# A change to a kernel

A Trainium2 kernel in raw Bass. Each change is traced through the code before it is run; then its result is given, and at the end why.

## The inputs

The reference program's inputs, by name, type and shape:

~~~text
L0_attn_x: float32 [4, 1024, 128]
L0_attn_Wq: float32 [128, 128]
L0_attn_bq: float32 [128]
L0_attn_Wk: float32 [128, 128]
L0_attn_bk: float32 [128]
L0_attn_Wv: float32 [128, 128]
L0_attn_bv: float32 [128]
L0_attn_Wo: float32 [128, 128]
L0_attn_bo: float32 [128]
L0_ffn_centroids: float32 [8, 128]
L0_ffn_ln_g: float32 [8, 128]
L0_ffn_ln_b: float32 [8, 128]
L0_ffn_W1: float32 [8, 128, 512]
L0_ffn_b1: float32 [8, 512]
L0_ffn_W2: float32 [8, 512, 128]
L0_ffn_b2: float32 [8, 128]
L1_attn_Wq: float32 [128, 1024]
L1_attn_Wk: float32 [128, 1024]
L1_attn_Wv: float32 [128, 1024]
L1_attn_Wproj: float32 [1024, 128]
L1_attn_q_rms_w: float32 [64]
L1_attn_k_rms_w: float32 [64]
L1_attn_omega: float32 [16]
L1_attn_u: float32 [16, 64]
L1_ffn_w1_w: float32 [512, 128]
L1_ffn_w1_s: float32 [512]
L1_ffn_w2_w: float32 [512, 128]
L1_ffn_w2_s: float32 [512]
L1_ffn_h1_w: float32 [512, 512]
L1_ffn_h1_s: float32 [512]
L1_ffn_h2_w: float32 [512, 512]
L1_ffn_h2_s: float32 [512]
L1_ffn_w3_w: float32 [128, 512]
L1_ffn_w3_s: float32 [128]
~~~

## The kernel

This version passes the check below. Parts that the changes do not touch are left out, as marked.

~~~python
from contextlib import ExitStack
from itertools import chain
import numpy as np
import concourse.bass as bass
from concourse import mybir
from concourse.alu_op_type import AluOpType as ALU
ACT = mybir.ActivationFunctionType
AX = mybir.AxisListType
F32 = mybir.dt.float32
F32R = mybir.dt.float32r
BF16 = mybir.dt.bfloat16
I32, U32 = mybir.dt.int32, mybir.dt.uint32
P = 128
BANK = 512
CHUNK = 512
TILES = CHUNK // P
# ... lines 17 to 20 left out
LOWEST = -3e38
def barrier(nc):
    nc.all_engine_barrier()
def early(nc, const, name):
    const["early"].append(nc.alloc_semaphore(name))
    return const["early"][-1]
# ... lines 27 to 48 stand in the diff
        order += [("max", k)] if k < TOTAL else []
        order += [("exp", k - LEAD)] if k >= LEAD else []
    at = {x: n for n, x in enumerate(order)}
    turns = [("max", 0)]
    for g in range(GROUPS + 1):
        turns += [("out", g - 1, 1)] if g > 0 else []
        turns += [("out", g, 0)] if g < GROUPS else []
        turns += [("max", g + 1)] if g + 1 < GROUPS else []
    turn_at = {x: n for n, x in enumerate(turns)}
    chunks = B * seq // CHUNK
    products = [("x", 0), ("x", 1), ("q", 0), ("k", 0), ("q", 1), ("k", 1), ("v", 0), ("x", 2), ("v", 1)]
    for c in range(2, chunks):
        products += [("q", c), ("k", c)] + ([("x", c + 1)] if c + 1 < chunks else []) + [("v", c)]
    product_at = {x: n for n, x in enumerate(products)}
    EARLY, NPROD, COL = 17, len(products), dim + 1
    scale = float(1.0 / np.sqrt(np.float32(dim)))
# ... lines 65 to 76 stand in the diff
            taken[0] += int(np.prod(shape[1:]))
            assert taken[0] <= NB * H * P
            return nc.alloc_sbuf_tensor_at(f"p0{n}", shape, dt, offset=place)
# ... lines 80 to 90 stand in the diff
        loaded1, loaded2 = [sem("loaded10"), sem("loaded11")], [sem("loaded20"), sem("loaded21")]
# ... lines 92 to 98 stand in the diff
        product, xT_full, high_full, low_full, v_full = sem("product"), sem("xT_full"), sem("high_full"), sem("low_full"), sem("v_full")
        stored = [sem("stored0"), sem("stored1")]
        def product_bank(n):
# ... lines 102 to 126 stand in the diff
        def store(c):
            for n, name in enumerate(("q0", "k0")):
                nc.sync.wait_ge(low_full, 2 * c + n + 1)
                for r, part in enumerate((high, low)):
                    nc.sync.dma_start(scr[name][r, :, c * CHUNK:(c + 1) * CHUNK], part[c % 2][:, n, :].bitcast(F32)).then_inc(stored[c % 2], 16)
# ... lines 132 to 147 stand in the diff
                    sp.wait_ge(cleared, 2)
                    load_first(sp, 1)
                if c == 5:
                    sp.wait_ge(cleared, 3)
# ... lines 152 to 159 stand in the diff
                if 0 < g and g + 1 < GROUPS:
                    sp.wait_ge(s2_full, NU * g)
# ... lines 162 to 186 stand in the diff
        def tensor_program():
            pe = nc.tensor
            def drained(n):
                kind, c = products[n]
                if kind == "x":
                    pe.wait_ge(xT_full, c + 1)
                elif kind == "v":
                    pe.wait_ge(v_full, c + 1)
                else:
                    pe.wait_ge(low_full, 2 * c + "qk".index(kind) + 1)
            def project(n):
                kind, c = products[n]
                bank = product_bank(n)
# ... lines 200 to 203 left out
                if kind == "x":
                    if c in X_PARTS:
                        pe.wait_ge(x_in[X_PARTS.index(c)], 16)
# ... lines 207 to 213 left out
                else:
# ... lines 215 to 218 left out
                    end = pe.matmul(bank, {"q": wq, "k": wk}[kind][:, :], xT[c % 2][:, :], start=True, stop=True)
                end.then_inc(product, 1)
            def room(x):
                n = at[x] - RING
                if n >= 0:
                    kind, k = order[n]
                    if kind == "max":
# ... lines 226 to 274 stand in the diff
                if n >= 0:
                    if turns[n][0] == "max":
                        pe.wait_ge(neg_full, turns[n][1] + 1)
                    else:
                        pe.wait_ge(y_full, 2 * turns[n][1] + turns[n][2] + 1)
# ... lines 280 to 286 stand in the diff
                for t in range(TILES):
                    end = pe.transpose(T[:, t * P:(t + 1) * P], oT[c][:, t * P:(t + 1) * P], const["ident"][:, :])
                end.then_inc(t_full, 1)
            pe.wait_ge(const["id_in"], 16)
            for n in range(EARLY):
# ... lines 292 to 299 stand in the diff
                    project(EARLY + k)
                elif EARLY + k == NPROD:
                    drained(NPROD - 2)
                    drained(NPROD - 1)
                if k % NU == 1 and NU < k <= TOTAL + 1:
                    turn_maxima(k // NU - 1)
                if k < LEAD:
                    continue
                g, u = divmod(k - LEAD, NU)
                if g < GROUPS:
                    scores(k - LEAD)
                if u in after:
                    for r in after[u][0] if g > 0 else ():
# ... lines 313 to 354 stand in the diff
                view = T.rearrange("p (t h w) -> p t h w", h=H, w=WIDE)
                b, m = divmod(g, per)
                dve.wait_ge(t_full, turn_at["out", g, c] + 1)
                if n > 0:
                    dve.wait_ge(y_full, n)
                dve.reciprocal(rec[:, :, :], view[:, :, :, dim]).then_inc(r_full, 1)
                dve.wait_ge(r_full, n + 1)
                to = y0[:, b * IT + c * TILES:b * IT + (c + 1) * TILES, m * H * dim:(m + 1) * H * dim].rearrange("p t (h d) -> p t h d", d=dim)
                dve.tensor_tensor(to, view[:, :, :, 0:dim], rec[:, :, :].unsqueeze(3).to_broadcast([P, TILES, H, dim]), ALU.mult).then_inc(y_full, 1)
            def drain(n):
                kind, c = products[n]
                if kind == "v":
                    if c == 0:
                        dve.wait_ge(v_in, 32)
                        dve.wait_ge(ones_set, 2)
                    dve.wait_ge(product, n + 1)
                    to = V[:, c * TILES:(c + 1) * TILES, 0:heads * COL].rearrange("p t (h d) -> p t h d", d=COL)[:, :, :, 0:dim]
                    dve.tensor_tensor(to, product_bank(n).rearrange("p (t h d) -> p t h d", h=heads, d=dim),
                                      bv[:, :].rearrange("p (h d) -> p h d", d=dim).unsqueeze(1).to_broadcast([P, TILES, heads, dim]), ALU.add).then_inc(v_full, 1)
                elif kind != "x":
                    i = "qk".index(kind)
# ... lines 376 to 382 stand in the diff
                drain(n)
            set_constants()
            for n in range(4, EARLY - 1):
                drain(n)
# ... lines 387 to 393 stand in the diff
                    drain(EARLY - 1 + k)
                if k % NU == NU - 1 and k < TOTAL:
                    gather(k // NU)
                if k % NU == 2 and NU < k <= TOTAL + 2:
                    negate(k // NU - 1)
# ... lines 399 to 407 stand in the diff
            def exponentials(q):
                g, u = divmod(q, NU)
# ... lines 410 to 423 stand in the diff
            def drain(n):
                kind, c = products[n]
                if kind == "v":
                    return
                act.wait_ge(product, n + 1)
                if kind == "x":
                    if c > 1:
                        act.wait_ge(product, product_at["v", c - 2] + 1)
                    act.activation(xT[c % 2][:, :], product_bank(n), ACT.Copy).then_inc(xT_full, 1)
                    return
                i = "qk".index(kind)
                if c > 1:
                    act.wait_ge(stored[c % 2], 16 * 4 * (c // 2))
                act.activation(high[c % 2][:, i, :], product_bank(n), ACT.Identity, bias=(bq, bk)[i][:, 0:1]).then_inc(high_full, 1)
            for d, name in ((wq, "wq0"), (bq, "bq0"), (wk, "wk0"), (bk, "bk0")):
                act.dma_start(d[:, :], ins[name]).then_inc(w_in, 16)
            act.dma_start(wv[:, :], ins["wv0"]).then_inc(v_in, 16)
            act.dma_start(bv[:, :], ins["bv0"].partition_broadcast(P)).then_inc(v_in, 16)
            act.wait_ge(w_in, 64)
# ... lines 443 to 457 stand in the diff
        sync_program()
        pool_program()
        tensor_program()
        vector_program()
        scalar_program()
        barrier(nc)
def attend_and_finish(nc, ps, const, ins, scr, result, B, S, heads, dim, hidden):
    NB, NP, RING, NE, CH = 3, 8, 3, 4, S // BANK
    PAIRS = heads // 2
    G, IT = B * PAIRS, S // P
    EXT, ROW = dim, 68
    units = [(c, j) for c in range(CH) for j in range((c + 1) * TILES)]
    NU = len(units)
# ... lines 471 to 477 left out
    rows = [(h, t, j0, j1) for h in range(2) for t in range(IT) for j0, j1 in halves((t + 1) * P)]
    NM, TURN = len(rows), 2 * TILES
# ... lines 480 to 482 left out
    def jobs(g, u):
        x = g + 2 if u >= TURN else g + 1
        first = sum(share[TURN:u]) if u >= TURN else early + sum(share[:u])
# ... lines 486 to 498 left out
    at = {job: d for d, job in enumerate(order)}
    freed = [0]
    for kind, _, _ in order:
# ... lines 502 to 508 left out
    with ExitStack() as ctx:
        spot = {}
        def own(name, shape, dt=F32):
            spot[name] = -(-nc.sbuf_base // 32) * 32
            return sbuf(nc, ctx, f"a1{name}", shape, dt)
        def over(name, shape, place, offset=0):
            return nc.alloc_sbuf_tensor_at(f"f{name}", shape, F32, offset=spot[place] + 4 * offset)
        QA, KA, QB, KB = ([own(f"{n}{b}", [P, 2, S], F32R) for b in range(NB)] for n in ("QA", "KA", "QB", "KB"))
        FQ, FK = ([own(f"{n}{b}", [P, 2, S]) for b in range(2)] for n in ("FQ", "FK"))
        V = [own(f"V{b}", [P, IT, P]) for b in range(NB)]
        prob = [own(f"prob{r}", [P, 2, BANK]) for r in range(NP)]
# ... lines 520 to 523 left out
        ones = own("ones", [P, 32])
        mx, mx2 = own("mx", [P, 2, 2, IT]), own("mx2", [P, 2, 2, IT // 2])
        neg = own("neg", [2 * IT, 2, P], F32R)
# ... lines 527 to 529 left out
        SD = [ps[:, NE + r, :] for r in range(RING)]
        O = ps[:, NE + RING, :]
        sem = lambda n: nc.alloc_semaphore(f"a1_{n}")
        loaded_f = [sem(f"loaded_f{b}") for b in range(2)]
        loaded_e, loaded_v = ([sem(f"{n}{b}") for b in range(NB)] for n in ("loaded_e", "loaded_v"))
        rounded, lowered = sem("rounded"), sem("lowered")
        row_in = [sem(f"row_in{b}") for b in range(NB)]
# ... lines 537 to 541 left out
        max_full, c_in, c_set, k_set = sem("max_full"), sem("c_in"), sem("c_set"), sem("k_set")
# ... lines 543 to 546 left out
        def load_f(x, k):
# ... lines 548 to 552 left out
            buf, name = ((FK, "k1"), (FQ, "q1"))[which]
            nc.sync.dma_start(buf[b][r * dim:(r + 1) * dim, h, :], heads_of(x, name)[:, h, :]).then_inc(loaded_f[b], 16)
        def load_e(x):
            b, (n, m) = x % NB, divmod(x, PAIRS)
            if x >= NB:
                nc.sync.wait_ge(valued, unit(x - NB, NU - 1) + 1)
# ... lines 559 to 562 left out
            nc.sync.dma_start(V[b][:, :, :], scr["v1"][n * S:n * S + S, m * P:m * P + P].rearrange("(t p) n -> p t n", p=P)).then_inc(loaded_v[b], 16)
        def copy_high(x, k):
# ... lines 565 to 567 left out
            nc.sync.dma_start(narrow[x % NB][0:dim, h, :].bitcast(F32), wide[x % NB][r:r + dim, h, :].bitcast(F32)).then_inc(loaded_e[x % NB], 16)
        SPLIT, LOW, PARTS, N_E = 4, 4, 8, 5
        def store(x, c):
            n, m = divmod(x, PAIRS)
            nc.sync.wait_ge(o_kept, x * CH + c + 1)
            nc.sync.dma_start(scr["y1"][m * P:m * P + P, n * S + c * BANK:n * S + c * BANK + BANK], raw[x % 2][c][:, :]).then_inc(stored[x % 2][c], 16)
# ... lines 574 to 579 left out
        def den_of_batch(n):
            for r in range(2):
                nc.sync.wait_ge(den_out[r], 32 * (n + 1) * PAIRS // 2)
            nc.sync.dma_start(inverse[:, :], scr["den"][n].rearrange("h (a i) -> (h a) i", a=P // heads)).then_inc(den_in, 16)
        def rec_of_batch(n):
            nc.sync.wait_ge(inverted, n + 1)
            nc.sync.dma_start(scr["rec"][n].rearrange("h (a i) -> (h a) i", a=P // heads), inverse[:, :]).then_inc(rec_out, 16)
# ... lines 587 to 616 left out
        def tensor_program():
            pe = nc.tensor
            def job(d):
                kind, x, k = order[d]
                b, bank = x % NB, SD[d % RING]
                if d >= RING:
                    if order[d - RING][0] == "den":
                        pe.wait_ge(den_kept, order[d - RING][1] + 1)
                    else:
                        pe.wait_ge(job_free, freed[d - RING + 1])
                if kind == "max":
                    h, t, j0, j1 = rows[k]
                    if k == 0:
                        pe.wait_ge(loaded_e[b], (x // NB + 1) * 16 * N_E)
                        if x == 0:
                            pe.wait_ge(c_set, SETS)
# ... lines 633 to 702 left out
        def vector_program():
            dve = nc.vector
            def job(d):
                kind, x, k = order[d]
                bank = SD[d % RING]
# ... lines 708 to 715 left out
                        dve.tensor_tensor_reduce(bank[:, 0:w], bank[:, 0:w], const["mask_ij"][:, BANK - w:BANK], 1.0, LOWEST, ALU.add, ALU.max,
                                                 mx[:, x % 2, h, t:t + 1]).then_inc(job_free, 1)
# ... lines 718 to 730 left out
            def lower(x, k):
                which, h = k % 2, k // 2
                buf, wide, lines = (FK, KB, slice(dim, P)) if which == 0 else (FQ, QB, slice(0, dim))
# ... lines 734 to 761 left out
        def scalar_program():
# ... lines 763 to 776 left out
            def row(x):
# ... lines 778 to 784 left out
            def split(x, k):
                which, h = k % 2, k // 2
                buf, wide = ((FK, KB), (FQ, QB))[which]
# ... lines 788 to 808 left out
        def gpsimd_program():
            pool = nc.gpsimd
            for g in range(G):
                for u, (c, j) in enumerate(units):
# ... lines 813 to 817 left out
                    if j == 1:
                        if g > 1:
                            pool.wait_ge(job_full, at["den", g - 2, 0] + 1)
                        first = weights_of(g, u - 1)
# ... lines 822 to 844 left out
        ends = ("in", "out")
# ... lines 846 to 863 left out
        def load_rec(c):
            if c > 1:
                nc.sync.wait_ge(scaled, PAIRS * (c - 1))
            n, half = divmod(c * CHUNK, S)
            for h in range(2):
                rows = scr["rec"][n, :, half:half + CHUNK].rearrange("(m h) i -> h m i", h=2)[h]
                for q in range(2):
                    nc.sync.dma_start(rec[c % 2][q][h * dim:(h + 1) * dim, :, :], rows[4 * q:4 * q + 4].partition_broadcast(dim)).then_inc(rec_in[c % 2], 16)
        def load_x(c):
            if c > 1:
                nc.sync.wait_ge(joined, c - 1)
            nc.sync.dma_start(x[c % 2][:, :, :], scr["x2"][chunk(c), :].rearrange("(t p) d -> p t d", p=P)).then_inc(x_in[c % 2], 16)
# ... lines 876 to 1095 left out
def middle(nc, ps, const, ins, scr, y0, tokens, experts, hidden, heads, dim):
    FC, HD = hidden // P, heads * dim
    PAIRS, NTILE, steps = HD // P, tokens // P, tokens // CHUNK
    NT = NTILE + experts - 1
    RB, NX, NS = 3, 6, 4
    with ExitStack() as ctx:
        own = lambda n, shape, dt=F32: sbuf(nc, ctx, f"m{n}", shape, dt)
        sem = lambda n: nc.alloc_semaphore(f"m_{n}")
        wo, bo, cent = own("wo", [P, P]), own("bo", [P, P]), own("cent", [P, experts])
        iota, eps, eps2 = own("iota", [P, TILES, experts]), own("eps", [P, 1]), own("eps2", [P, 1])
        before, ones = own("before", [P, P], BF16), own("onesb", [P, P], BF16)
# ... lines 1107 to 1145 left out
        ident = const["ident"][:, :]
        tiles = lambda view: view.rearrange("p (t d) -> p t d", d=P)
        w_first, w_small, w_rest = sem("w_first"), sem("w_small"), sem("w_rest")
        first = [(wo[:, :], ins["wo0"]), (bo[:, :], ins["bo0"].partition_broadcast(P)), (cent[:, :], ins["cent"]),
# ... lines 1150 to 1153 left out
        rest = [(w2[:, :, :, :], ins["w2"]), (wq[:, :], ins["wq1"]), (wv[:, :], ins["wv1"])]
# ... lines 1155 to 1240 left out
        def vector_first():
# ... lines 1242 to 1289 left out
            def locate(c):
                dve.wait_ge(ranks, c + 1)
                rk = ps[:, 5, 0:TILES * experts].rearrange("p (t e) -> p t e", e=experts)
# ... lines 1293 to 1419 left out
        def sync_experts():
            sp = nc.sync
# ... lines 1422 to 1424 left out
            for n in range(NT):
                row = sp.value_load(info[0:1, 1, n:n + 1], min_val=0, max_val=experts * tokens + (NT - 1) * P)
# ... lines 1427 to 1486 left out
        def scalar_experts():
            act = nc.scalar
            for n in range(NT + 2):
# ... lines 1490 to 1495 left out
                if n > 1:
                    row = act.value_load(info[0:1, 1, n - 2:n - 1], min_val=0, max_val=experts * tokens + (NT - 1) * P)
# ... lines 1498 to 1501 left out
        t_full, xT_full, z_full, weighted, aug_kept = sem("t_full"), sem("xT_full"), sem("z_full"), sem("weighted"), sem("aug_kept")
# ... lines 1503 to 1525 left out
        at = {job: k for k, job in enumerate(line)}
        def sync_last():
            sp = nc.sync
# ... lines 1529 to 1562 left out
        def tensor_last():
            pe = nc.tensor
            def job(k):
                kind, a, b = line[k]
                bank = ps[:, 6 + k % 2, :]
# ... lines 1568 to 1621 left out
        def pair(n):
            return ps[:, 2 * (n % 3):2 * (n % 3) + 2, :].rearrange("p a n -> p (a n)")
        def vector_last():
# ... lines 1625 to 1648 left out
            def reduce(n):
# ... lines 1650 to 1653 left out
                dve.tensor_reduce(ss[i % 2][:, :], sq[i % 2][:, :].rearrange("p (h d) -> p h d", d=dim), axis=AX.X, op=ALU.add).then_inc(reduced, 1)
            def scale(n):
# ... lines 1656 to 1660 left out
                if i >= 3:
                    a = n // 3 * 3 + kind
                    old = [m for m in range(n) if kinds(m)[1] != WV][-3]
                    dve.wait_ge(t_full, at["half", old, 1] + 1)
# ... lines 1665 to 1667 left out
                dve.tensor_tensor(qk[i % 3][:, :].rearrange("p (h d) -> p h d", d=dim), pair(n).rearrange("p (h d) -> p h d", d=dim),
                                  ss[i % 2][:, :].unsqueeze(2).to_broadcast([P, heads, dim]), ALU.mult).then_inc(scaled, 1)
# ... lines 1670 to 1674 left out
            def gates_b(c):
# ... lines 1676 to 1684 left out
                if c > 0:
                    dve.wait_ge(t_full, at["aug", c - 1, 0] + 1)
# ... lines 1687 to 1711 left out
        def scalar_last():
# ... lines 1713 to 1716 left out
            def keep_x(c):
                act.wait_ge(t_full, at["xT", c, 0] + 1)
                if c > 1:
                    act.wait_ge(product, 12 * (c - 1))
                act.activation(xT[c % 2][:, :], ps[:, 6 + at["xT", c, 0] % 2, :], ACT.Copy).then_inc(xT_full, 1)
            def keep_z(c):
                act.wait_ge(t_full, at["gate", c, 0] + 1)
                if c > 1:
                    act.wait_ge(aug_full, c - 1)
                act.activation(z[c % 2][:, :, :].rearrange("p t h -> p (t h)"), ps[:, 6 + at["gate", c, 0] % 2, 0:TILES * heads], ACT.Copy).then_inc(z_full, 1)
            def square(n):
# ... lines 1728 to 1731 left out
                act.activation(sq[i % 2][:, :], pair(n), ACT.Square).then_inc(squared, 1)
            def root3(n):
                i = nth(n)
                act.wait_ge(reduced, i + 1)
                act.activation(ss[i % 2][:, :], ss[i % 2][:, :], ACT.Sqrt, scale=1.0 / dim, bias=eps[:, 0:1]).then_inc(rooted3, 1)
            def keep_v(n):
                tile, _ = kinds(n)
# ... lines 1739 to 1741 left out
                act.activation(v[tile % 2][:, :], pair(n), ACT.Copy).then_inc(v_full, 1)
            def weigh(n, half):
                tile, kind = kinds(n)
                view = ps[:, 6 + at["half", n, half] % 2, :].rearrange("p (m i) -> p m i", i=P)
                act.wait_ge(t_full, at["half", n, half] + 1)
                if half == 0 and tile > 1:
                    act.wait_ge(qk_out[tile % 2], 32 * (tile // 2))
                act.activation(qkT[tile % 2][:, kind, half * 4:half * 4 + 4, :], view, ACT.Copy, scale=(wqn, wkn)[kind][:, 0:1]).then_inc(weighted, 1)
            def soften(c):
                act.wait_ge(gated, 8 * c + 1)
                act.activation(zabs[:, :, :], zabs[:, :, :], ACT.Exp, scale=-1.0).then_inc(soft, 1)
                act.wait_ge(soft, 2 * c + 1)
                act.activation(zabs[:, :, :], zabs[:, :, :], ACT.Ln, bias=1.0).then_inc(soft, 1)
            def keep_aug(c):
                act.wait_ge(t_full, at["aug", c, 0] + 1)
                if c > 0:
                    act.wait_ge(g_out, 16 * c)
                act.activation(augT[:, :], ps[0:4 * heads, 6 + at["aug", c, 0] % 2, :], ACT.Copy).then_inc(aug_kept, 1)
# ... lines 1760 to 1803 left out
def build(nc, ins, result, B, S, upto=5):
    tokens = B * S
    H0, H1, DIM1 = 16, 16, 64
    D0 = P // H0
    ps = nc.alloc_psum_tensor("ps", [P, 8, BANK], F32)
    ZSTEP = 16 * P
    ZROWS = -(-(8 * tokens + (tokens // P + 7) * P) // ZSTEP) * ZSTEP
    def scratch(name, shape):
        return nc.dram_tensor(name, shape, F32, kind="Internal").ap()
    scr = {"q0": scratch("s_q0", [2, P, tokens]), "k0": scratch("s_k0", [2, P, tokens]),
           "x2": scratch("s_x2", [tokens, P]), "ku": scratch("s_ku", [H1, DIM1]),
           "q1": scratch("s_q1", [H1 * DIM1, tokens]), "k1": scratch("s_k1", [H1 * DIM1, tokens]),
           "v1": scratch("s_v1", [tokens, H1 * DIM1]), "g1": scratch("s_g1", [4 * H1, tokens]),
           "y1": scratch("s_y1", [H1 * DIM1, tokens]),
           "den": scratch("s_den", [B, H1, S]), "rec": scratch("s_rec", [B, H1, S]),
           "xs": scratch("s_xs", [ZROWS, P])}
    with ExitStack() as ctx:
        const = {n: sbuf(nc, ctx, f"c_{n}", s, d) for n, s, d in (
            ("ident", [P, P], F32), ("identb", [P, P], BF16), ("mask_ji_add", [P, P], BF16), ("mask_ij", [P, BANK], BF16),
            ("ones", [P, 1], F32))}
# ... lines 1824 to 1831 stand in the diff
        with front:
            y0 = sbuf(nc, front, "y0", [P, tokens // P, P])
            attention0(nc, ps, const, ins, scr, y0, B, H0, D0, S)
            middle(nc, ps, const, ins, scr, y0, tokens, 8, 512, H1, DIM1)
        if upto >= 4:
            attend_and_finish(nc, ps, const, ins, scr, result, B, S, H1, DIM1, 512)
def layout(a):
    f = np.float32
    x = a["L0_attn_x"]
    B, S, _ = x.shape
    E, _, F = a["L0_ffn_W1"].shape
# ... lines 1843 to 1867 left out
    o["sort"] = np.concatenate([P * np.arange(32, dtype=f), np.tril(np.ones((E, E), f)).reshape(-1), np.arange(n_list, dtype=f), P * np.arange(n_list, dtype=f)])
    o["ident"] = np.eye(P, dtype=f)
    upper = np.triu(np.ones((P, P), f), 1)
    o["mask_ij"] = upper * f(MASKED)
    o["mask_ji_add"] = upper.T * f(MASKED)
    pos = np.arange(S, dtype=f) - f(S // 2)
    q = np.zeros((P - POS, S), f)
    q[0] = q[1] = -pos
    q[2] = q[3] = 1.0
# ... lines 1877 to 1885 stand in the diff
    return o, B, S
def kernel(**inputs):
    import concourse.bacc as bacc
    from concourse.bass_utils import run_bass_kernel_spmd
    arrays, B, S = layout({k: np.asarray(v) for k, v in inputs.items()})
    nc = bacc.Bacc("TRN2", target_bir_lowering=False, num_devices=1)
    given, ins = {}, {}
    for name, a in arrays.items():
        given[f"in_{name}"] = np.ascontiguousarray(a)
        ins[name] = nc.dram_tensor(f"in_{name}", a.shape, mybir.dt.from_np(a.dtype), kind="ExternalInput").ap()
# ... lines 1896 to 1899 left out
~~~

## The check

Each version is built for the chip and then run in the instruction-level simulator with its race detector on. The run must end, and the outputs must be finite and agree with the reference within bounds. A version can fail by a data race, a semaphore race, a deadlock, NaN or inf, wrong values, a read of memory that it has not written, or a refusal by the build. The simulator fills memory that was never written with NaN and refuses most reads of bytes that still belong to an earlier tile. The race detector takes semaphore waits and drains, with what follows from them, as order. Queue order serves between TensorE's matmuls and transposes, except in the row-tile case below; on another engine it does not order a compute instruction's write after an earlier compute instruction's read, whatever the distance. It also counts as data races, when nothing orders them, two engines on one PSUM bank and 32-partition quadrant, reads included; two matmuls from different row tiles of one tiling mode into one bank and quadrant; and two Pool instructions in which different Q7 cores both read or both write the same 16 partitions, the cores being counted from each operand's start partition. A wait on an engine's compute instruction covers its earlier compute instructions. Most reads of SBUF or PSUM bytes last written under another tensor's name are refused, padding included.

## Change 1, to the kernel above

~~~diff
--- before.py
+++ after.py
@@ -27,22 +27,31 @@
 def sbuf(nc, ctx, name, shape, dt=F32):
     return ctx.enter_context(nc.sbuf_tensor(name, shape, dt))
 def attention0(nc, ps, const, ins, scr, y0, B, heads, dim, seq):
-    H, HALF = 4, 2
+    H, HALF, PAIR = 4, 2, 2
     IT, GROUPS, per = seq // P, B * heads // H, heads // H
-    POSROW, NEGROW = 3 * H * dim, 3 * H * dim + 2
+    FIRST, NEGROW, ROWS = 3, 2, 3 + 3 * PAIR * dim
+    base_of = lambda m: m * P // 2
     RING, WIDE, SLOT = 3, P // H, H * P
-    blocks1 = [(t, j) for t in range(IT) for j in range(t + 1)]
+    units1 = [((t, j), (t, j + 1)) for t in range(IT) for j in range(0, t, 2)] + [((t, t), (t + 2, t + 2)) for t in range(0, IT, 4)]
     rows = [(c, j) for c in range(HALF) for j in range((c + 1) * TILES)]
     begin = lambda c, j: max(j, c * TILES)
     blocks2 = [(c, j, t) for c, j in rows for t in range(begin(c, j), (c + 1) * TILES)]
+    units2 = []
+    for c in range(HALF):
+        units2 += [((c, j, t), (c, j, t + 1)) for j in range(c * TILES) for t in range(c * TILES, (c + 1) * TILES, 2)]
+        a = range(c * TILES, (c + 1) * TILES)
+        units2 += [((c, a[i], a[k]), (c, a[i2], a[k2])) for i, k, i2, k2 in ((0, 0, 1, 1), (0, 1, 0, 2), (0, 3, 2, 3), (1, 2, 1, 3), (2, 2, 3, 3))]
     NB, NR = len(blocks2), len(rows)
     NU = NB // 2
+    assert len(units1) == len(units2) == NU
+    unit_of = {x: u for u, pair in enumerate(units2) for x in pair}
     LEAD = NU + 6
-    last_unit = [max(b for b, x in enumerate(blocks2) if x[:2] == r) // 2 for r in rows]
-    row_of = [rows.index(x[:2]) for x in blocks2]
+    last_unit = [max(u for x, u in unit_of.items() if x[:2] == r) for r in rows]
     CLOSE = [TILES - 1, NR - 1]
-    after = {2: ((NR - 2, NR - 1), ()), 5: ((), (0, 1, 2, 3)), 8: ((), (4,)), 11: ((), (5, 6)), 14: ((), (7,)), 17: ((), (8, 9))}
-    assert all(last_unit[r] < u for u, (_, mine) in after.items() for r in mine)
+    after = {1: ((9,), ()), 2: ((10,), ()), 3: ((11,), ()), 5: ((), (0,)), 6: ((), (1,)), 7: ((), (2,)), 8: ((), (3,)),
+             10: ((), (4,)), 11: ((), (5,)), 13: ((), (6,)), 15: ((), (7,)), 17: ((), (8,))}
+    in_turn = [r for u in after for r in after[u][1]] + [r for u in after for r in after[u][0]]
+    assert all(last_unit[r] < u for u, (_, mine) in after.items() for r in mine) and sorted(in_turn) == list(range(NR))
     TOTAL = GROUPS * NU
     order = []
     for k in range(TOTAL + LEAD):
@@ -65,12 +74,12 @@
     with ExitStack() as ctx:
         own = lambda n, shape, dt=F32: sbuf(nc, ctx, f"a0{n}", shape, dt)
         Q, K = ([own(f"{n}{b}", [P, seq], F32R) for b in range(2)] for n in "QK")
-        BQ, BK = ([own(f"B{n}{b}", [P, IT, H, P], F32R) for b in range(2)] for n in "QK")
+        BQ, BK = ([own(f"B{n}{b}", [P, PAIR, seq], F32R) for b in range(2)] for n in "QK")
         V = own("V", [P, B * IT, heads * COL + P // H - COL])
         wq, wk, wv, bv = own("wq", [P, P]), own("wk", [P, P]), own("wv", [P, P]), own("bv", [P, P])
         bq, bk = own("bq", [P, 1]), own("bk", [P, 1])
         base = -(-nc.sbuf_base // 32) * 32
-        prob = own("prob", [P, NB, H, P])
+        prob = own("prob", [P, H, NB, P])
         taken = [0]
         def over(n, shape, dt=F32):
             place = base + 4 * taken[0]
@@ -80,11 +89,10 @@
         x = over("x", [P, chunks * TILES, P])
         xT = [over(f"xT{r}", [P, CHUNK]) for r in range(2)]
         high, low = ([over(f"{n}{r}", [P, 2, CHUNK], F32R) for r in range(2)] for n in ("high", "low"))
-        rest = {"a0bq": over("rbq", [P, 4 * seq])[96:98, :], "a0q": over("rq", [P, seq])[96:98, :], "a0k": over("rk", [P, seq])[96:99, :]}
-        rest["a0bk"] = y0[96:98, :, :].rearrange("p t n -> p (t n)")
+        rest = {n: over(n, [P, w * seq]) for n, w in (("a0q", 1), ("a0k", 1), ("a0bq", PAIR), ("a0bk", PAIR))}
         oT = [own(f"oT{c}", [P, BANK]) for c in range(HALF)]
-        grid = [own(f"grid{b}", [P, IT * IT, H]) for b in range(2)]
-        mx, neg = own("mx", [P, IT, H]), own("neg", [IT * H, P], F32R)
+        grid = [own(f"grid{b}", [P, H, IT * IT]) for b in range(2)]
+        mx, neg = own("mx", [P, H, IT]), own("neg", [IT * H, P], F32R)
         rec = own("rec", [P, TILES, H])
         O, T = ps[:, 2 * RING, :], ps[:, 2 * RING + 1, :]
         sem = lambda n: early(nc, const, f"a0_{n}")
@@ -92,7 +100,7 @@
         row_in, preset = [sem("row_in0"), sem("row_in1")], sem("preset")
         s1_full, s1_free, s2_full, p_full, p_free = sem("s1_full"), sem("s1_free"), sem("s2_full"), sem("p_full"), sem("p_free")
         o_free, t_full, mx_done, neg_full, r_full, y_full = sem("o_free"), sem("t_full"), sem("mx_done"), sem("neg_full"), sem("r_full"), sem("y_full")
-        N1, N2 = 16 * (3 + 3 * H), 16 * (3 + 3 * H)
+        N_LOAD = 16 * 4 * H
         X_PARTS = [0, 1, 2, 4, chunks]
         x_in, w_in, v_in, staged = [sem(f"x_in{r}") for r in range(4)], sem("w_in"), sem("v_in"), sem("staged")
         cleared, cleared_first, ones_set, scaled, at_rest = sem("cleared"), sem("cleared_first"), sem("ones_set"), sem("scaled"), sem("at_rest")
@@ -102,25 +110,24 @@
             return ps[:, n % 8 if n < EARLY - 1 else 6 + n % 2, :]
         def banks(x):
             n = 2 * (at[x] % RING)
-            return ps[:, n:n + 2, :].rearrange("p a (h n) -> p (a h) n", n=P)
+            return ps[:, n:n + 2, :].rearrange("p m (h a n) -> p (m h) a n", h=PAIR, n=P)
+        def half(x, m):
+            return ps[:, 2 * (at[x] % RING) + m, :].rearrange("p (h a n) -> p h a n", h=PAIR, n=P)
         def load_first(engine, g):
-            engine_parts(engine, Q[g % 2], "q0", (0, 0, 1), BK[g % 2], "k0", (0, 1, 0), g, loaded1[g % 2])
+            operands(engine, Q[g % 2], "q0", BK[g % 2], "k0", g, loaded1[g % 2])
         def load_second(engine, g):
-            b, m = divmod(g, per)
-            engine_parts(engine, K[g % 2], "k0", (0, 1, 0), BQ[g % 2], "q0", (0, 0, 1), g, loaded2[g % 2])
-        def engine_parts(engine, still, still_of, still_parts, moving, moving_of, moving_parts, g, done):
+            operands(engine, K[g % 2], "k0", BQ[g % 2], "q0", g, loaded2[g % 2])
+        def operands(engine, still, still_of, moving, moving_of, g, done):
             b, m = divmod(g, per)
             tokens = slice(b * seq, (b + 1) * seq)
             for r in range(2):
                 engine.wait_ge(stored[r], 16 * 4 * (b + 1))
-            for r in range(3):
-                lines = slice(r * H * dim, (r + 1) * H * dim)
-                engine.dma_start(still[lines, :].bitcast(F32), scr[still_of][still_parts[r], m * H * dim:(m + 1) * H * dim, tokens]).then_inc(done, 16)
-            for r in range(3):
-                for h in range(H):
-                    lines, row = slice((r * H + h) * dim, (r * H + h + 1) * dim), (m * H + h) * dim
-                    engine.dma_start(moving[lines, :, h, :].bitcast(F32),
-                                     scr[moving_of][moving_parts[r], row:row + dim, tokens].rearrange("d (t n) -> d t n", n=P)).then_inc(done, 16)
+            for h in range(H):
+                row, to = (m * H + h) * dim, base_of(h // PAIR) + FIRST + 3 * (h % PAIR) * dim
+                for buf, name in ((still, still_of), (moving[:, h % PAIR, :], moving_of)):
+                    for r, n in PARTS[name]:
+                        engine.dma_start(buf[to + r * dim:to + (r + n) * dim, :].bitcast(F32), scr[name][0:n, row:row + dim, tokens]).then_inc(done, 16)
+        PARTS = {"q0": ((0, 1), (1, 2)), "k0": ((0, 2), (2, 1))}
         def load_x(part):
             first, end = X_PARTS[part:part + 2]
             nc.sync.dma_start(x[:, first * TILES:end * TILES, :], ins["x"][first * CHUNK:end * CHUNK, :].rearrange("(t p) d -> p t d", p=P)).then_inc(x_in[part], 16)
@@ -132,16 +139,14 @@
         def sync_program():
             sp = nc.sync
             sp.dma_start(const["ident"][:, :], ins["ident"]).then_inc(const["id_in"], 16)
-            load_x(0)
-            load_x(1)
+            for part in range(4):
+                load_x(part)
             for d, name in ((const["mask"], "mask_ij"), (const["mask_add"], "mask_ji_add")):
                 sp.dma_start(d[:, :], ins[name]).then_inc(const["c_in"], 16)
-            load_x(2)
             store(0)
             store(1)
             sp.wait_ge(cleared_first, 1)
             load_first(sp, 0)
-            load_x(3)
             for c in range(2, chunks):
                 store(c)
                 if c == 3:
@@ -152,8 +157,10 @@
                     load_second(sp, 1)
             for g in range(GROUPS):
                 sp.wait_ge(neg_full, g + 1)
-                sp.dma_start(BQ[g % 2][NEGROW:NEGROW + 1, :, :, :].rearrange("p t h n -> p (t h) n").bitcast(F32),
-                             neg[:, :].bitcast(F32)).then_inc(row_in[g % 2], 16)
+                for m in range(PAIR):
+                    row = base_of(m) + NEGROW
+                    sp.dma_start(BQ[g % 2][row:row + 1, :, :].bitcast(F32),
+                                 neg[m * PAIR * IT:(m + 1) * PAIR * IT, :].bitcast(F32)).then_inc(row_in[g % 2], 16)
                 if g + 2 < GROUPS:
                     sp.wait_ge(s1_full, NU * (g + 1))
                     load_first(sp, g + 2)
@@ -162,25 +169,32 @@
                     load_second(sp, g + 1)
         def pool_program():
             pool = nc.gpsimd
-            for name in rest:
-                pool.dma_start(rest[name], ins[name]).then_inc(staged, 16)
-            pool.memset(BQ[0][:, :, :, :].bitcast(F32), 0.0).then_inc(cleared, 1)
-            pool.wait_ge(staged, 16 * len(rest))
+            ends = [base_of(m) for m in range(PAIR)]
+            def at_ends(buf, name):
+                for r in ends:
+                    to = buf[r:r + FIRST, :, :].rearrange("p h i -> p (h i)") if buf in BQ + BK else buf[r:r + FIRST, :]
+                    pool.tensor_copy(to, rest[name][r:r + FIRST, :]).then_inc(at_rest, 1)
+            for name in ("a0q", "a0bk", "a0k", "a0bq"):
+                for r in ends:
+                    pool.dma_start(rest[name][r:r + FIRST, :], ins[name]).then_inc(staged, 16)
+            pool.memset(BQ[0][:, :, :].bitcast(F32), 0.0).then_inc(cleared, 1)
+            pool.wait_ge(staged, 16 * PAIR * len(rest))
             pool.wait_ge(cleared, 1)
-            pool.tensor_copy(Q[0][96:98, :], rest["a0q"]).then_inc(at_rest, 1)
             pool.wait_ge(cleared_first, 1)
-            pool.tensor_copy(BK[0][96:98, :, :, :].rearrange("p t h n -> p (t h n)"), rest["a0bk"]).then_inc(at_rest, 1)
-            pool.tensor_copy(K[0][96:99, :], rest["a0k"]).then_inc(at_rest, 1)
-            pool.tensor_copy(BQ[0][96:98, :, :, :].rearrange("p t h n -> p (t h n)"), rest["a0bq"]).then_inc(at_rest, 1)
-            pool.wait_ge(at_rest, 4)
+            at_ends(Q[0], "a0q")
+            at_ends(BK[0], "a0bk")
+            at_ends(K[0], "a0k")
+            at_ends(BQ[0], "a0bq")
+            pool.wait_ge(at_rest, 8)
             for buf in (BK[1], BQ[1]):
-                pool.memset(buf[:, :, :, :].bitcast(F32), 0.0).then_inc(cleared, 1)
+                pool.memset(buf[:, :, :].bitcast(F32), 0.0).then_inc(cleared, 1)
             pool.wait_ge(cleared, 3)
-            pool.tensor_copy(Q[1][96:98, :], rest["a0q"]).then_inc(at_rest, 1)
-            pool.tensor_copy(K[1][96:99, :], rest["a0k"]).then_inc(at_rest, 1)
-            pool.tensor_copy(BK[1][96:98, :, :, :].rearrange("p t h n -> p (t h n)"), rest["a0bk"]).then_inc(at_rest, 1)
-            pool.tensor_copy(BQ[1][96:98, :, :, :].rearrange("p t h n -> p (t h n)"), rest["a0bq"]).then_inc(at_rest, 1)
-            pool.wait_ge(const["c_set"], const["n_set"])
+            at_ends(Q[1], "a0q")
+            at_ends(BK[1], "a0bk")
+            at_ends(K[1], "a0k")
+            at_ends(BQ[1], "a0bq")
+            pool.wait_ge(const["c_set"], 3)
+            pool.wait_ge(at_rest, 16)
             for k in range(const["n_zeroed"]):
                 pool.wait_ge(y_full, k + 1)
                 pool.dma_start(const["xs_part"](k), const["zero"][:, :].unsqueeze(1).to_broadcast(const["xs_shape"])).then_inc(const["zeroed"], 16)
@@ -226,49 +240,69 @@
                         pe.wait_ge(s1_free, k + 1)
                     else:
                         pe.wait_ge(p_full, k + 1)
+            def hide(x, mask, whole, a):
+                for m in range(PAIR):
+                    bank = half(x, m)
+                    out, n = (bank, BANK) if whole else (bank[:, :, a, :], PAIR * P)
+                    end = pe.matmul(out, const["identb"][:, :], mask[:, 0:n], start=False, stop=True)
+                return end
             def maxima(k):
                 g, u = divmod(k, NU)
                 if u == 0:
-                    pe.wait_ge(loaded1[g % 2], N1 * (g // 2 + 1))
+                    pe.wait_ge(loaded1[g % 2], N_LOAD * (g // 2 + 1))
                     if g < 2:
-                        pe.wait_ge(at_rest, (2, 7)[g])
+                        pe.wait_ge(at_rest, (4, 12)[g])
                 room(("max", k))
-                first = 2 * (at["max", k] % RING)
-                for i in range(2):
-                    t, j = blocks1[2 * u + i]
-                    bank = ps[:, first + i, :]
-                    end = pe.matmul(bank, Q[g % 2][0:NEGROW, t * P:(t + 1) * P], BK[g % 2][0:NEGROW, j, :, :].rearrange("p h n -> p (h n)"),
-                                    start=True, stop=t != j)
-                    if t == j:
-                        end = pe.matmul(bank, const["identb"][:, :], const["above"][:, :], start=False, stop=True)
+                (t, j), (t2, j2) = units1[u]
+                x = ("max", k)
+                if t == t2:
+                    for m in range(PAIR):
+                        r = base_of(m)
+                        end = pe.matmul(half(x, m), Q[g % 2][r:r + ROWS, t * P:(t + 1) * P],
+                                        BK[g % 2][r:r + ROWS, :, j * P:(j + 2) * P], start=True, stop=t != j2)
+                else:
+                    for a, (i, j) in enumerate(units1[u]):
+                        for m in range(PAIR):
+                            r = base_of(m)
+                            end = pe.matmul(half(x, m)[:, :, a, :], Q[g % 2][r:r + ROWS, i * P:(i + 1) * P], BK[g % 2][r:r + ROWS, :, j * P:(j + 1) * P],
+                                            start=a == 0, stop=False)
+                if t2 == j2:
+                    end = hide(x, const["above"], t == j, 1)
                 end.then_inc(s1_full, 1)
             def scores(q):
                 g, u = divmod(q, NU)
                 if u == 0:
-                    pe.wait_ge(loaded2[g % 2], N2 * (g // 2 + 1))
-                    pe.wait_ge(row_in[g % 2], 16 * (g // 2 + 1))
+                    pe.wait_ge(loaded2[g % 2], N_LOAD * (g // 2 + 1))
+                    pe.wait_ge(row_in[g % 2], 16 * PAIR * (g // 2 + 1))
                     if g < 2:
-                        pe.wait_ge(at_rest, (4, 8)[g])
+                        pe.wait_ge(at_rest, (8, 16)[g])
                 room(("exp", q))
-                first = 2 * (at["exp", q] % RING)
-                for i in range(2):
-                    c, j, t = blocks2[2 * u + i]
-                    bank = ps[:, first + i, :]
-                    end = pe.matmul(bank, K[g % 2][0:NEGROW + 1, j * P:(j + 1) * P], BQ[g % 2][0:NEGROW + 1, t, :, :].rearrange("p h n -> p (h n)"),
-                                    start=True, stop=t != j)
-                    if t == j:
-                        end = pe.matmul(bank, const["identb"][:, :], const["below"][:, :], start=False, stop=True)
+                (c, j, t), (c2, j2, t2) = units2[u]
+                x = ("exp", q)
+                if j == j2:
+                    for m in range(PAIR):
+                        r = base_of(m)
+                        end = pe.matmul(half(x, m), K[g % 2][r:r + ROWS, j * P:(j + 1) * P],
+                                        BQ[g % 2][r:r + ROWS, :, t * P:(t + 2) * P], start=True, stop=t != j)
+                else:
+                    for a, (_, key, query) in enumerate(units2[u]):
+                        for m in range(PAIR):
+                            r = base_of(m)
+                            end = pe.matmul(half(x, m)[:, :, a, :], K[g % 2][r:r + ROWS, key * P:(key + 1) * P], BQ[g % 2][r:r + ROWS, :, query * P:(query + 1) * P],
+                                            start=a == 0, stop=a == 1 and t2 != j2)
+                if t2 == j2:
+                    end = hide(x, const["below"], True, 0)
                 end.then_inc(s2_full, 1)
             def values(g, r):
                 c, j = rows[r]
-                first, n = row_of.index(r), row_of.count(r)
+                mine = [n for n, x in enumerate(blocks2) if x[:2] == (c, j)]
                 pe.wait_ge(p_full, g * NU + last_unit[r] + 1)
                 if j == 0 and 2 * g + c > 0:
                     pe.wait_ge(o_free, 2 * g + c)
                 off = (begin(c, j) - c * TILES) * P
                 for h in range(H):
                     end = pe.matmul(O[h * WIDE:(h + 1) * WIDE, off:BANK], V[:, g // per * IT + j, (g % per * H + h) * COL:(g % per * H + h) * COL + WIDE],
-                                    prob[:, first:first + n, h, :], start=j == 0, stop=r == CLOSE[c])
+                                    prob[:, h, mine[0]:mine[-1] + 1, :], start=j == 0, stop=r == CLOSE[c])
                 end.then_inc(p_free, 1)
             def turn_room(x):
                 n = turn_at[x] - 1
@@ -280,7 +314,7 @@
             def turn_maxima(g):
                 turn_room(("max", g))
                 pe.wait_ge(mx_done, g + 1)
-                pe.transpose(T[0:IT * H, 0:P], mx[:, :, :].rearrange("p t h -> p (t h)"), const["ident"][:, :]).then_inc(t_full, 1)
+                pe.transpose(T[0:IT * H, 0:P], mx[:, :, :].rearrange("p h t -> p (h t)"), const["ident"][:, :]).then_inc(t_full, 1)
             def turn_out(g, c):
                 turn_room(("out", g, c))
                 pe.wait_ge(o_free, 2 * g + c + 1)
@@ -292,8 +326,8 @@
                 project(n)
             for n in range(8, EARLY - 3):
                 drained(n)
-            pe.wait_ge(const["c_set"], const["n_set"])
-            for k in range(TOTAL + LEAD + 5):
+            pe.wait_ge(const["c_cast"], 5)
+            for k in range(TOTAL + LEAD + 7):
                 if k < TOTAL:
                     maxima(k)
                 if EARLY + k < NPROD:
@@ -313,42 +347,34 @@
                         values(g - 1, r)
                     for r in after[u][1] if g < GROUPS else ():
                         values(g, r)
-                if u == 4 and g > 0:
+                if u == 6 and g > 0:
                     turn_out(g - 1, 1)
-                if u == 7 and g < GROUPS:
+                if u == 11 and g < GROUPS:
                     turn_out(g, 0)
         def set_constants():
             dve, done = nc.vector, const["c_set"]
             dve.memset(const["mask_ij"][:, :], 0.0).then_inc(done, 1)
             dve.memset(const["zero"][:, :], 0.0).then_inc(done, 1)
             dve.memset(const["ones"][:, :], 1.0).then_inc(done, 1)
-            dve.wait_ge(const["id_in"], 16)
-            dve.tensor_copy(const["identb"][:, :], const["ident"][:, :]).then_inc(done, 1)
-            dve.wait_ge(const["c_in"], 32)
-            dve.tensor_copy(const["mask_ji_add"][:, :], const["mask_add"][:, :]).then_inc(done, 1)
-            dve.wait_ge(done, 1)
-            dve.tensor_copy(const["mask_ij"][:, BANK - P:BANK], const["mask"][:, :]).then_inc(done, 1)
-            for name, one in (("above", "mask"), ("below", "mask_add")):
-                dve.tensor_copy(const[name][:, :].rearrange("p (h n) -> p h n", n=P), const[one][:, :].unsqueeze(1).to_broadcast([P, 4, P])).then_inc(done, 1)
         def vector_program():
             dve = nc.vector
             def reduce(k):
                 g, u = divmod(k, NU)
-                (t, j), (t2, j2) = blocks1[2 * u:2 * u + 2]
+                (t, j), (t2, j2) = units1[u]
                 a, b = t * IT + j, t2 * IT + j2
                 dve.wait_ge(s1_full, k + 1)
                 if u == 0 and g > 1:
                     dve.wait_ge(mx_done, g - 1)
-                dve.tensor_reduce(grid[g % 2][:, a:b + 1:b - a, :], banks(("max", k)), axis=AX.X, op=ALU.max).then_inc(s1_free, 1)
+                dve.tensor_reduce(grid[g % 2][:, :, a:b + 1:b - a], banks(("max", k)), axis=AX.X, op=ALU.max).then_inc(s1_free, 1)
             def gather(g):
                 dve.wait_ge(s1_free, NU * (g + 1))
                 if g > 0:
                     dve.wait_ge(t_full, turn_at["max", g - 1] + 1)
-                dve.tensor_reduce(mx[:, :, :], grid[g % 2][:, :, :].rearrange("p (t j) h -> p t h j", j=IT), axis=AX.X, op=ALU.max).then_inc(mx_done, 1)
+                dve.tensor_reduce(mx[:, :, :], grid[g % 2][:, :, :].rearrange("p h (t j) -> p h t j", j=IT), axis=AX.X, op=ALU.max).then_inc(mx_done, 1)
             def negate(g):
                 dve.wait_ge(t_full, turn_at["max", g] + 1)
                 if g > 0:
-                    dve.wait_ge(row_in[(g - 1) % 2], 16 * ((g - 1) // 2 + 1))
+                    dve.wait_ge(row_in[(g - 1) % 2], 16 * PAIR * ((g - 1) // 2 + 1))
                 dve.tensor_scalar(neg[:, :], T[0:IT * H, 0:P], -1.0, None, ALU.mult).then_inc(neg_full, 1)
             def finish(g, c):
                 n = 2 * g + c
@@ -376,7 +402,7 @@
                     dve.wait_ge(high_full, 2 * c + i + 1)
                     dve.scalar_tensor_tensor(low[c % 2][:, i, :], product_bank(n), (bq, bk)[i][:, 0:1], high[c % 2][:, i, :].bitcast(F32),
                                              ALU.add, ALU.subtract).then_inc(low_full, 1)
-            dve.memset(BK[0][:, :, :, :].bitcast(F32), 0.0).then_inc(cleared_first, 1)
+            dve.memset(BK[0][:, :, :].bitcast(F32), 0.0).then_inc(cleared_first, 1)
             dve.memset(V[:, :, 0:heads * COL].rearrange("p t (h d) -> p t h d", d=COL)[:, :, :, dim:COL], 1.0).then_inc(ones_set, 1)
             dve.memset(V[:, :, heads * COL:], 1.0).then_inc(ones_set, 1)
             for n in range(4):
@@ -387,7 +413,7 @@
             for b in range(2):
                 dve.memset(grid[b][:, :, :], LOWEST).then_inc(preset, 1)
             dve.wait_ge(preset, 2)
-            for k in range(TOTAL + LEAD + 6):
+            for k in range(TOTAL + LEAD + 8):
                 if k < TOTAL:
                     reduce(k)
                 if EARLY - 1 + k < NPROD:
@@ -399,9 +425,9 @@
                 if k < LEAD:
                     continue
                 g, u = divmod(k - LEAD, NU)
-                if u == 5 and g > 0:
+                if u == 7 and g > 0:
                     finish(g - 1, 1)
-                if u == 8 and g < GROUPS:
+                if u == 12 and g < GROUPS:
                     finish(g, 0)
         def scalar_program():
             act = nc.scalar
@@ -410,14 +436,15 @@
                 act.wait_ge(s2_full, q + 1)
                 if q == 0:
                     act.wait_ge(product, NPROD)
-                    act.wait_ge(at_rest, 8)
+                    act.wait_ge(at_rest, 16)
                     for r in range(2):
                         act.wait_ge(stored[r], 16 * 4 * chunks // 2)
                 if g > 0:
-                    act.wait_ge(p_free, NR * (g - 1) + row_of[2 * u + 1] + 1)
-                act.activation(prob[:, 2 * u:2 * u + 2, :, :].rearrange("p a h n -> p (a h) n"), banks(("exp", q)), ACT.Exp).then_inc(p_full, 1)
+                    act.wait_ge(p_free, NR * (g - 1) + max(in_turn.index(rows.index(x[:2])) for x in units2[u]) + 1)
+                a, b = (blocks2.index(x) for x in units2[u])
+                act.activation(prob[:, :, a:b + 1:b - a, :], banks(("exp", q)), ACT.Exp).then_inc(p_full, 1)
             def copy_out(g, c):
-                act.wait_ge(p_free, NR * g + CLOSE[c] + 1)
+                act.wait_ge(p_free, NR * g + in_turn.index(CLOSE[c]) + 1)
                 if g > 0:
                     act.wait_ge(t_full, turn_at["out", g - 1, c] + 1)
                 act.activation(oT[c][:, :], O, ACT.Copy).then_inc(o_free, 1)
@@ -443,15 +470,26 @@
             act.activation(wq[:, :], wq[:, :], ACT.Copy, scale=scale).then_inc(scaled, 1)
             act.activation(bq[:, :], bq[:, :], ACT.Copy, scale=scale).then_inc(scaled, 1)
             act.wait_ge(scaled, 2)
-            for n in range(NPROD):
+            for n in range(EARLY - 1):
+                drain(n)
+            act.wait_ge(const["id_in"], 16)
+            act.wait_ge(const["c_in"], 32)
+            act.wait_ge(const["c_set"], 3)
+            cast = const["c_cast"]
+            act.activation(const["identb"][:, :], const["ident"][:, :], ACT.Copy).then_inc(cast, 1)
+            for name, one in (("above", "mask"), ("below", "mask_add")):
+                act.activation(const[name][:, :].rearrange("p (h n) -> p h n", n=P), const[one][:, :].unsqueeze(1).to_broadcast([P, 4, P]), ACT.Copy).then_inc(cast, 1)
+            act.activation(const["mask_ji_add"][:, :], const["mask_add"][:, :], ACT.Copy).then_inc(cast, 1)
+            act.activation(const["mask_ij"][:, BANK - P:BANK], const["mask"][:, :], ACT.Copy).then_inc(cast, 1)
+            for n in range(EARLY - 1, NPROD):
                 drain(n)
             act.wait_ge(cleared, 1)
             load_second(act, 0)
-            for q in range(TOTAL + 4):
+            for q in range(TOTAL + 5):
                 g, u = divmod(q, NU)
-                if u == 3 and g > 0:
+                if u == 4 and g > 0:
                     copy_out(g - 1, 1)
-                if u == 6 and g < GROUPS:
+                if u == 9 and g < GROUPS:
                     copy_out(g, 0)
                 if q < TOTAL:
                     exponentials(q)
@@ -1824,8 +1862,7 @@
         front = ctx.enter_context(ExitStack())
         const.update({n: sbuf(nc, front, f"c_{n}", [P, BANK], d) for n, d in (("zero", F32), ("above", BF16), ("below", BF16))})
         const.update({n: sbuf(nc, front, f"c_{n}", [P, P]) for n in ("mask", "mask_add")})
-        const.update({n: nc.alloc_semaphore(n) for n in ("id_in", "c_in", "c_set")})
-        const["n_set"] = 8
+        const.update({n: nc.alloc_semaphore(n) for n in ("id_in", "c_in", "c_set", "c_cast")})
         const["early"], const["zeroed"], const["n_zeroed"] = [], nc.alloc_semaphore("zeroed"), ZROWS // ZSTEP
         const["xs_shape"] = [P, ZSTEP // BANK, BANK]
         const["xs_part"] = lambda k: scr["xs"][k * ZSTEP:(k + 1) * ZSTEP, :].rearrange("(p a) d -> p (a d)", p=P).rearrange("p (r n) -> p r n", n=BANK)
@@ -1877,9 +1914,9 @@
     k1 = np.zeros((P - POS, S), f)
     k1[MAXROW - POS] = 1.0
     o["qpos"], o["kpos1"] = q, k1
-    one, four = np.ones(S, f), lambda r: np.tile(r.reshape(S // P, 1, P), (1, 4, 1)).reshape(4 * S)
-    o["a0q"], o["a0k"] = np.stack([-pos, one]), np.stack([one, pos, one])
-    o["a0bq"], o["a0bk"] = np.stack([four(-pos), four(one)]), np.stack([four(one), four(pos)])
+    one, zero, two = np.ones(S, f), np.zeros(S, f), lambda r: np.tile(r, 2)
+    o["a0q"], o["a0k"] = np.stack([-pos, one, zero]), np.stack([one, pos, one])
+    o["a0bq"], o["a0bk"] = np.stack([two(-pos), two(one), two(zero)]), np.stack([two(one), two(pos), two(zero)])
     o["jpos"] = C(np.tile(pos, B).reshape(B * S // CHUNK, TILES, P).transpose(0, 2, 1))
     o["slopes"] = np.array([2.0 ** (-(n + 1) / 2) for n in range(16)], f)
     o["iota"] = np.tile(np.arange(E, dtype=f) - E, (TILES, 1))
~~~

### Trace

1. The hunks, in order.
- Shapes: adds PAIR=2, FIRST=3, NEGROW=2, ROWS=51, `base_of(m)`=0 or 64, `units1`, `units2`, a new `after`, and `in_turn`.
- Buffers: BQ/BK become [P,2,seq], prob [P,H,NB,P], grid [P,H,64], mx [P,H,IT]. `rest` becomes four full tensors over prob.
- Semaphores: N_LOAD=256 replaces N1/N2.
- Loads: `operands` replaces `engine_parts`. `load_x` parts all come first. The max row goes out as two DMAs.
- Pool: `at_ends` makes 16 increments of `at_rest`.
- PE: two row tiles per unit, `hide`, new `values` slicing, turns at u=6 and u=11.
- DVE and ACT: casts move to ACT under `c_cast`; `copy_out` at 4 and 9, `finish` at 7 and 12.
- Layout: three-row constants, doubled for the moving side.

2. Units. IT=8. `units1`: t=1..7 gives 1+1+2+2+3+3+4=16 pairs, plus (0,0)/(2,2) and (4,4)/(6,6), so 18. `units2`: 5 for c=0, 8+5 for c=1, so 18. `blocks2` has 10+26=36 entries and NU=18, so the length assert holds. The five patterns name all ten blocks on or below the diagonal, once each.

3. `after`. Last units of rows 0..8 are 2,3,4,4,6,8,10,12,15; their turns are 5,6,7,8,10,11,13,15,17. Each is strictly later. `in_turn` is 0..8 followed by 9,10,11, which sorts to range(12). Both asserts hold.

4. Row layout. Head h starts at base + 3 + 24·(h%2): rows 3..26 and 27..50, then 67..90 and 91..114. `PARTS` gives q as high, high, low and k as high, low, high. The products are qh·kh, qh·kl, ql·kh, as before. Rows 0..2 give −pos·1 + 1·pos + 0 for the maxima, and add 1·neg for the scores. Every one of the 51 rows read has a writer.

5. Load count: 4 heads × 2 buffers × 2 parts = 16 DMAs, 256 increments, equal to `N_LOAD = 16 * 4 * H`. Sizes match: [16,1024] against [2,8,1024], and [1,2,1024] against [16,128]. Is such a reshaping DMA accepted? The earlier code paired [1,32,128] with [32,128], which differ only by a leading 1. The Trainium skill does not say how the builder matches shapes, so this stays a residual risk. In content the order agrees: `neg` rows are (h t), and the BQ row is h, then t·128+n.

6. Row tiles and banks. Do tiles at rows 0 and 64 ever meet in one bank? `half(x, m)` is bank 2·(at%3)+m, so even banks 0,2,4 take only tile 0 and odd banks only tile 64. The PSUM page's cross-row-tile warning is met. `hide` uses K=128, which is another tiling mode, and follows in the TensorE queue. Early projections in those banks are drained before `maxima(0)`. The single increment on the last matmul is enough, because the TensorE page says that matmuls complete in program order even across tiles.

7. Accumulation bits. In the diagonal pair, a=0 has start=True, which clears the bank's bits and writes its columns. a=1 has start=False onto clear bits, so it overwrites, per the PSUM page. `hide` then adds over all 512 columns; both blocks are diagonal there. For odd t (first trip (1,0),(1,1)) `hide` covers only a=1, 256 columns. For unit (0,3),(2,3), t2≠j2, so no mask is added. All are correct.

8. Column orders. `banks` yields (m h), a, n, matching `prob[:, :, a:b+1:b-a, :]` and the grid slice. b>a always (0/18, 36/54, or adjacent), so each slice has two entries. `values` reads prob[:, h, first..last], contiguous per row.

9. `at_ends` now also writes NEGROW, which a DMA overwrites. Are they ordered? BQ[0] is done at at_rest 8. `neg_full` 1 follows `turn_maxima(0)` at k=19, after `maxima(18)` waited for 12. BQ[1] is done at 16. `neg_full` 2 follows k=37, where `maxima(37)` needs p_full of exp 11, and ACT waited `at_rest, 16` before exp 0. The order therefore exists for both buffers.

10. `at_rest` thresholds. Copies go Q0, BK0, K0, BQ0 (2,4,6,8), then Q1, BK1, K1, BQ1 (10..16). The waits (4,12) and (8,16) match. Pool copies start at partition 0 or 64 on core 0; each memset, where another core writes 64–79, is separated by `wait_ge(cleared, …)` or `wait_ge(at_rest, 8)`. Copies among themselves share core 0.

11. The `over` region, with chunks=8 (taken from the seen c==5 loop and parts): 4096+1024+4096+6144=15360 floats against 18432. Exp 0 waits for product, at_rest and stored, which covers every user of it. SBUF elsewhere shrinks.

12. Constants. ACT casts wait for id_in, c_in 32 and c_set 3, so `mask_ij`'s memset precedes its copy. PE waits for c_cast 5. ACT's drains 0..15 need only products 0..15, stores and DVE drains, none waiting on a cast. Sync issues c_in before `store(0)`, so no cycle forms. Pool waits c_set 3, which covers the zero memset. Whether a left-out line still reads `const["n_set"]` cannot be seen.

13. Main-loop cycles. Maxima in iteration q wait for exp q−2, scores for a freed max. ACT before exp 4 waits for row 11 of g−1, issued at PE u=3; its own wait needs only exps of g−1, and the ring at most exp 1. Before exp 9 it waits for row 3, issued at u=8, needing exp 4 and ring exp 6. `values(g,4)` at u=10 needs that copy, and `values(g,0)` at u=5 the one at u=4. No cycle appears.

14. T turns on PE: max0 k=19, out(0,0) 35, max1 37, out(0,1) 48, out(1,0) 53, max2 55, the order of `turns`. DVE empties at 20, 36, 38, 49, 54, 56. Tails: ACT +5 reaches u=4, PE +7 u=6, DVE +8 u=7. All final turns run.

15. `neg` reuse: `negate` waits 32 per earlier group, matching two DMAs. BQ's row for g is overwritten only after g−2's scores, which precede the turn on PE.

16. No certain fault follows from the printed lines. The riskiest new access is the pair of row tiles, kept to separate banks by `2 * (at[x] % RING) + m`; the reshaped DMAs remain the main doubt. The forecast is a pass.

Verdict before the run: it passes the check (chance of passing: 72 in 100).

### Result

The version produced NaN or inf.

~~~text
NonfiniteError: a0rec has 1232 nonfinite elements, 7.51953125%
~~~

## Trying a fix

The second operand of `finish`'s multiply repeats `rec` over `dim` = 8: 16384 elements, so 1232 means 154 reciprocals. In `maxima`, the added `for a, (i, j) in enumerate(units1[u])` rebinds `j`. For (0,0)/(2,2) it ends at 2, for (4,4)/(6,6) at 6, so `t == j` is false and `hide` masks only a=1. Blocks (0,0) and (4,4) keep future keys. Their position term exceeds the query's own by up to 127; past about 88 every allowed exponential underflows. That is about 39 rows of one tile in four heads, near 154. The sums are zero or too small, and the reciprocals infinite. The repair must keep `t, j` for `hide`. Renaming the loop variables does so at the source; `scores` already uses `key` and `query`.

~~~diff
--- before.py
+++ after.py
@@ -262,8 +262,8 @@
                                         BK[g % 2][r:r + ROWS, :, j * P:(j + 2) * P], start=True, stop=t != j2)
                 else:
-                    for a, (i, j) in enumerate(units1[u]):
+                    for a, (query, key) in enumerate(units1[u]):
                         for m in range(PAIR):
                             r = base_of(m)
-                            end = pe.matmul(half(x, m)[:, :, a, :], Q[g % 2][r:r + ROWS, i * P:(i + 1) * P], BK[g % 2][r:r + ROWS, :, j * P:(j + 1) * P],
+                            end = pe.matmul(half(x, m)[:, :, a, :], Q[g % 2][r:r + ROWS, query * P:(query + 1) * P], BK[g % 2][r:r + ROWS, :, key * P:(key + 1) * P],
                                             start=a == 0, stop=False)
                 if t2 == j2:
~~~

With `j` intact, `t == j` holds for both diagonal pairs, so `hide` adds the mask over all 512 columns and each maximum covers allowed keys only. Each denominator then contains a term near one. No wait, buffer or instruction count changes; the two masks merely widen from 256 to 512 columns within their banks. What remains is a second fault hidden behind this early stop, such as a race at a later group or in the reshaped DMAs. Chance of passing: 88 in 100.

The patched version passed the check.

The run confirms that, with `j` left at its unpacked value, the check passes; the patched version was not run on a chip. It cures the fault and adds no order. It gives up no overlap and no part of the change. The row count per tile was an estimate that the run did not test separately. The doubt about the reshaped DMAs did not come true in this check. `scores` does not have this fault: its loop leaves `j` alone, and it passes the literal True.

## Why change 1 failed

The rule is Python's: a `for` target rebinds its name in the enclosing function, and the name keeps the last trip's value after the loop. It is read from the code. In the first kernel each trip unpacked `t, j = blocks1[2 * u + i]` and tested `if t == j:` inside the loop, so the test saw its own block. The wrong column count is built into the program, so a chip would be harmed too (not run).

The trace in hindsight. Step 7 failed: "`hide` then adds over all 512 columns; both blocks are diagonal there." It took `t == j` at the values of the unpacking line and did not run the loop between. Running ((0,0),(2,2)) by hand, a=1 sets `j` to 2 before `hide` is called, so `out` is `bank[:, :, 1, :]` and n is 256. The printed lines show this without a run, so step 16's "No certain fault follows from the printed lines" fails as well.

Step 7's odd-t case, (1,0),(1,1), is right, because the only loop of that branch in `maxima` binds `m` and its body `r`, not `j`, and False is wanted there.

Step 16 named the row tiles and the reshaped DMAs as the main risks; the patched version keeps both and passes. Step 2, on the units, holds, and so do the column orders of step 8. Its list "0/18, 36/54, or adjacent" fits only the grid slice: `prob` also takes pairs such as 0/4 and 3/8, but there too b>a and each slice has two entries.

To carry over. When code after a loop reads a name, as `t == j` does here, check whether the loop's targets or its body rebind that name, and evaluate the expression with the values after the last trip.
